# A change to a kernel

A Trainium2 kernel in raw Bass for eight cores. Each change is traced through the code before it is run; then its result is given, and at the end why.

## The inputs

From the reference program:

~~~python
kernel_name = 'mk_adaln_d1_jaxref_1024_30a9f1'
~~~

The reference program's inputs, by name, type and shape, before any split over the cores:

~~~text
L0_attn_x: float32 [8, 4096, 1024]
L0_attn_ln1_w: float32 [1024]
L0_attn_ln1_b: float32 [1024]
L0_attn_q_w: float32 [1024, 1024]
L0_attn_q_b: float32 [1024]
L0_attn_k_w: float32 [1024, 1024]
L0_attn_k_b: float32 [1024]
L0_attn_v_w: float32 [1024, 1024]
L0_attn_v_b: float32 [1024]
L0_attn_o_w: float32 [1024, 1024]
L0_attn_o_b: float32 [1024]
L0_attn_ln2_w: float32 [1024]
L0_attn_ln2_b: float32 [1024]
L0_attn_fc_w: float32 [4096, 1024]
L0_attn_fc_b: float32 [4096]
L0_attn_proj_w: float32 [1024, 4096]
L0_attn_proj_b: float32 [1024]
L0_ffn_w_gate: float32 [4096, 1024]
L0_ffn_w_up: float32 [4096, 1024]
L0_ffn_w_down: float32 [1024, 4096]
L0_c: float32 [8, 1024]
L0_wmod: float32 [1024, 6144]
~~~

## The kernel

This version passes the check below. Parts that the changes do not touch are left out, as marked.

~~~python
import numpy as np
import ml_dtypes
from contextlib import ExitStack
import concourse.bass as bass
import concourse.mybir as mybir
from concourse.bass_utils import run_bass_kernel_spmd
F32 = mybir.dt.float32
BF16 = mybir.dt.bfloat16
FP8 = mybir.dt.float8e4
I32 = mybir.dt.int32
AF = mybir.ActivationFunctionType
ALU = mybir.AluOpType
AX = mybir.AxisListType.X
D = 1024
H = 16
INNER = 4096
KC = D // 128
# ... lines 18 to 21 left out
def build_nc(ttot=TTOT):
    NX = ttot // CX
    NP = NX
    NT = ttot // 128
    nc = bass.Bass("TRN2", target_bir_lowering=False)
    dr = {}
    def din(name, shape, dt=F32):
        dr[name] = nc.dram_tensor(name, list(shape), dt, kind="ExternalInput").ap()
# ... lines 30 to 43 left out
    def dscr(name, shape, dt):
        return nc.dram_tensor(name, list(shape), dt, kind="Internal").ap()
# ... lines 46 to 49 left out
    scr_v = [dscr("scr_v0", [2, H, 128, 64], BF16), dscr("scr_v1", [2, H, 128, 64], BF16)]
# ... lines 51 to 54 left out
    BASE = 16512
    def at(name, kib, shape, dt=F32, extra=0):
        return nc.alloc_sbuf_tensor_at(name, list(shape), dt,
                                       offset=BASE + int(kib * 1024) + extra)
    def sem(name):
        return ctx.enter_context(nc.semaphore(name))
    def psal(name):
        return ctx.enter_context(nc.psum_tensor(name, [128, 512], F32))
    Wv = at("Wv", 0, [128, KC, D], BF16)
    Wk = at("Wk", 16, [128, KC, D], BF16)
    Wq = at("Wq", 32, [128, KC, D], BF16)
    Wo = at("Wo", 48, [128, KC, D], BF16)
# ... lines 67 to 71 left out
    Vg = at("Vg", 84, [128, 32, 64], BF16)
    Eb = [at("Eb%d" % i, 88 + i, [128, 512], BF16) for i in range(2)]
    Rb = [at("Rb%d" % i, 90 + 2 * i, [128, 512]) for i in range(2)]
    mask = at("mask_s", 94, [128, 512], BF16)
    xr = [at("xr%d" % j, 96 + 4 * j, [128, D]) for j in range(2)]
    xn = [at("xn%d" % j, 104 + 2 * j, [128, D], BF16) for j in range(2)]
    xnT = [at("xnT%d" % b, 108 + 4 * b, [128, KC, CX], BF16) for b in range(2)]
    FB = 229344 - 32768 - BASE
    hb = [at("hb%d" % i, 0, [128, D], extra=(FB + 24576, FB + 28672, 132 * 1024, 136 * 1024,
# ... lines 81 to 83 left out
    g1 = at("g1", 140, [128, D])
    sa = at("sa", 144, [128, D])
    vb = at("vb", 148, [128, D])
    obt = at("obt", 152, [128, D])
    Sm = [at("Sm%d" % i, 156 + i, [128, 512], BF16) for i in range(2)]
    rec = at("rec", 158, [128, 512])
# ... lines 90 to 97 stand in the diff
    x2r = [at("x2r%d" % i, (96, 100, 124, 128)[i], [128, D]) for i in range(4)]
    xn2 = [at("xn2_%d" % j, 104 + 2 * j, [128, D], BF16) for j in range(2)]
# ... lines 100 to 108 left out
    Uw = at("Uw", 0, [128, KC, INNER], FP8, extra=229344 - 32768 - BASE)
# ... lines 110 to 130 left out
    ident = sm("ident_s", [128, 128], BF16)
    ones64 = sm("ones64", [128, 64], BF16)
    onecol = sm("onecol", [128, 1])
    cfm = sm("cfm_s", [128, KC])
    siluc = sm("siluc", [128, KC])
    qb = sm("qb_s", [128, KC]); kb = sm("kb_s", [128, KC])
    ln1w = sm("ln1w_s", [128, KC]); ln1b = sm("ln1b_s", [128, KC])
    ln2w = sm("ln2w_s", [128, KC]); ln2b = sm("ln2b_s", [128, KC])
    fcb = sm("fcb_s", [128, 32])
# ... lines 140 to 143 left out
    mv = [sm("mv%d" % j, [128, 2]) for j in range(2)]
    mv2 = [sm("mv2_%d" % j, [128, 2]) for j in range(2)]
    va = [sm("va%d" % j, [128, 1]) for j in range(2)]
    rs = [sm("rs%d" % j, [128, 1]) for j in range(2)]
# ... lines 148 to 163 left out
    P = [psal("P%d" % i) for i in range(8)]
    TR = P[3][:, :].bitcast(BF16)
# ... lines 166 to 172 stand in the diff
    wv_in = sem("wv_in"); wk_in = sem("wk_in"); wq_in = sem("wq_in"); wo_in = sem("wo_in")
# ... lines 174 to 180 stand in the diff
    tr_mm = sem("tr_mm"); ev_out = sem("ev_out")
    v_mm = sem("v_mm"); v_out = sem("v_out"); v_st = sem("v_st"); vg_in = sem("vg_in")
    kq_mm = sem("kq_mm"); kq_act = sem("kq_act"); kq_out = sem("kq_out")
    kd_in = sem("kd_in"); qd_in = sem("qd_in")
    at_ln = sem("at_ln"); at_SA = sem("at_SA"); at_SB = sem("at_SB"); at_mask = sem("at_mask")
# ... lines 186 to 198 stand in the diff
    pj_mm = sem("pj_mm"); pj_t = sem("pj_t"); pj_g = sem("pj_g"); pj_out = sem("pj_out")
    xp_in = [sem("xp_in%d" % j) for j in range(2)]
# ... lines 201 to 208 left out
    u_in = [sem("u_in%d" % i) for i in range(4)]
# ... lines 210 to 236 stand in the diff
                xadd(("v", c, n), v_out, 4 * c + n + 1)
            elif c >= 2:
# ... lines 239 to 243 left out
    for u in range(16):
        xadd(("f", 0, u), gelu_out, 2 * u + 2)
        if u in OAFTER:
            n = OAFTER.index(u)
# ... lines 248 to 301 left out
    gsteps = {}
    for q in range(32):
        gsteps.setdefault(1 + q * (CM - 1) // 32, []).append(q)
    MODCOL = (2, 3, 4, 5)
    def bg_src(s):
        kind, w, b = s
        if kind == "mod":
            kc, hf = b // 2, b % 2
            c0 = MODCOL[w] * D + 512 * hf
# ... lines 311 to 318 left out
    def bg_parts(c):
# ... lines 320 to 323 left out
        elif c in MODC:
# ... lines 325 to 330 left out
    xtile = lambda i: dr["x"][128 * i:128 * (i + 1), :]
# ... lines 332 to 348 stand in the diff
                s.wait_ge(ln_t, j + 1)
                s.dma_start(out=xr[j][:], in_=xtile(2 + j)).then_inc(x_in[j], 16)
            def x2_load(i):
# ... lines 352 to 355 left out
                elif i < 4:
# ... lines 357 to 366 left out
            def v_store(c, j):
                s.wait_ge(v_out, 4 * c + 2 * j + 2)
                if c >= 2 and j == 0:
                    s.wait_ge(vg_in, 32 * (c - 1))
# ... lines 371 to 376 stand in the diff
                        s.dma_start(out=dst[64 * th:64 * th + 64, :].rearrange(
# ... lines 378 to 383 left out
            def pj_load(r):
                s.dma_start(out=PJ[:, 8 * r:8 * r + 8, :],
# ... lines 386 to 391 stand in the diff
                        s.dma_start(out=xr[j][:], in_=xtile(2 * (c + 2) + j)
                                    ).then_inc(x_in[j], 16)
                if c == NX - 2:
# ... lines 395 to 406 stand in the diff
                        s.dma_start(out=scr_mod[3 - m:4 - m, :], in_=gacc[m][0:1, :]
# ... lines 408 to 412 left out
                if c < NX:
                    s.wait_ge(kq_out, 8 * c + 4)
                    if c > 0:
                        s.wait_ge(at_SB, 4 * c)
# ... lines 417 to 426 left out
                if c > 0:
# ... lines 428 to 430 left out
                    for par in range(2):
                        for th in range(2):
                            s.dma_start(out=amid[(c - 1) % 2][64 * par:64 * par + 64, :,
# ... lines 434 to 459 stand in the diff
            pj_load(1)
            x2_store(NX - 1, 0)
            x2_store(NX - 1, 1)
            def bg_store(q):
                kind, w, b = bgflat[q]
                if kind == "tern":
# ... lines 466 to 482 left out
            def x1_load(i):
                s.wait_ge(x1_st[i % 2], 16 * (i // 2 + 1))
                if i < 4:
                    last = (2 * NP - 2) % 4
                    s.wait_ge(pj_out, 4 * NP if i in (last, last + 1) else 4 * (NP - 1))
# ... lines 488 to 491 left out
            for c in range(NP):
# ... lines 493 to 496 left out
                for j in range(2):
# ... lines 498 to 501 left out
                    s.dma_start(out=xp[j][:], in_=xtile(2 * c + j)).then_inc(xp_in[j], 16)
# ... lines 503 to 508 left out
                if c == NP - 1:
# ... lines 510 to 520 left out
                    s.wait_ge(fc_mm, 32 * NP)
# ... lines 522 to 560 left out
            for i in range(4):
# ... lines 562 to 570 stand in the diff
            def rstd(ag, agv, mvt, va_s, vav, vat, rst, rs_s):
                g.wait_ge(ag, agv)
                g.tensor_tensor(out=vat[:], in0=mvt[:, 1:2], in1=epsc[:], op=ALU.add
                                ).then_inc(va_s, 1)
                g.wait_ge(va_s, vav)
                g.tensor_tensor(out=rst[:], in0=vat[:], in1=halfc[:], op=ALU.pow
                                ).then_inc(rs_s, 1)
            ncast = [0]
            def cast_piece():
# ... lines 580 to 589 left out
                else:
                    r = m - 8
                    g.dma_start(out=scr_pj[256 * r:256 * (r + 1), :],
                                in_=dr["projT"][256 * r:256 * (r + 1), :]
                                ).then_inc(cast_done[m % 2], 16)
            def fca_piece(gr):
                g.dma_start(out=FCa[gr][:], in_=dr["fcT"][:, 512 * gr:512 * (gr + 1)].rearrange(
                    "(k p) m -> p k m", p=128)).then_inc(fca_in[gr], 16)
            g.wait_ge(init_done, 1)
            per = -(-24 // max(1, NX - 4))
            for c in range(-1, NX):
# ... lines 601 to 615 stand in the diff
                if c == NX - 3:
# ... lines 617 to 623 left out
                    fca_piece(3)
# ... lines 625 to 633 stand in the diff
            mb = [P[0], P[1], P[2], P[4]]
            for kc in range(KC):
                t.wait_ge(wm_in[kc % 3], 16 * (kc // 3 + 1))
                for n in range(4):
                    mm = t.matmul(out=mb[n][:], lhsT=siluc[:, kc:kc + 1].broadcast_to((128, 128)),
                                  rhs=wm[kc % 3][:, 512 * n:512 * (n + 1)],
                                  start=(kc == 0), stop=(kc == KC - 1))
                mm.then_inc(wm_used, 1)
# ... lines 642 to 649 left out
            def tr_x(c, r):
                if r == 0:
                    t.wait_ge(xn_out, 2 * c + 2)
                if 8 * c + 4 * r > 0:
                    t.wait_ge(ev_out, 8 * c + 4 * r)
                tr_half(xn, r).then_inc(tr_mm, 1)
            def tr_p(c, r):
                if r == 0:
                    t.wait_ge(xn2_out, 2 * c + 2)
                if c == 0 and r == 0:
                    t.wait_ge(ev_out, 8 * NX)
                else:
                    t.wait_ge(pev_out, 8 * c + 4 * r)
                for m in range(2):
                    if r == 0 and c == MODC[m] + 2:
                        t.wait_ge(mod_ev, 2 * m + 6)
                tr_half(xn2, r).then_inc(ptr_mm, 1)
# ... lines 667 to 672 left out
            def attn_S(a):
                c, st = a // 4, a % 4
                if st == 0:
                    t.wait_ge(kd_in, 64 * (c + 1))
                    t.wait_ge(qd_in, 64 * (c + 1))
                if a > 0:
                    t.wait_ge(at_mask, 2 * a)
                for gi in range(4):
                    g = 4 * st + gi
                    for th, bank, done in ((0, SA, at_SA), (1, SB, at_SB)):
                        mm = t.matmul(out=bank[:, 128 * gi:128 * (gi + 1)],
                                      lhsT=Kd[64 * th:64 * th + 64, g::16],
                                      rhs=Qd[64 * th:64 * th + 64, g::16],
                                      start=True, stop=True)
                        if gi == 3:
                            mm.then_inc(done, 1)
            def attn_ND(a):
# ... lines 690 to 699 left out
                if st == 0:
                    t.wait_ge(vg_in, 32 * (c + 1))
# ... lines 702 to 709 left out
            t.wait_ge(consts_in, 16 * NCONST)
            tr_x(0, 0)
            tr_x(0, 1)
            t.wait_ge(mod_out, 4)
            t.wait_ge(init_done, 1)
# ... lines 715 to 741 left out
            for c in range(NX):
                xt = xnT[c % 2]
# ... lines 744 to 761 stand in the diff
                        if c == 0 and n == 4:
                            t.wait_ge(wq_in, 16)
                        Wt = Wk if n < 4 else Wq
                        bank = xbank("kq", c, n)
# ... lines 766 to 773 left out
                    elif kind == "v":
                        if c == 0 and n == 0:
                            t.wait_ge(wv_in, 16)
                        bank = xbank("v", c, n)
                        j, hf = n // 2, n % 2
                        for kc in range(KC):
                            mm = t.matmul(out=bank[:], lhsT=xt[:, kc, 128 * j:128 * (j + 1)],
                                          rhs=Wv[:, kc, 512 * hf:512 * (hf + 1)],
                                          start=(kc == 0), stop=(kc == KC - 1))
# ... lines 783 to 789 stand in the diff
                            tr_p(0, (sl - 11) // 2)
                if c == CM:
                    t.wait_ge(gx_step, 32)
# ... lines 793 to 798 left out
            for u in range(16):
                a0 = 4 * (NX - 1)
# ... lines 801 to 826 left out
            for k, r in enumerate(PJPART):
                t.wait_ge(pj_in[r], 16)
                for u in range(4):
# ... lines 830 to 837 stand in the diff
                    fc_use(c, u, pbank("f", c, u))
                    if c == CS + 1 and u == 4:
                        t.wait_ge(sum_step, 1)
                        t.matmul(out=P[7][:, 0:3], lhsT=onecol[:].broadcast_to((128, 128)),
                                 rhs=ptot[:], start=True, stop=True).then_inc(sum_mm, 1)
                for m in range(2):
                    if c == MODC[m] + 1:
                        t.wait_ge(acc_step, 16 * (m + 1))
                        t.matmul(out=P[7][:], lhsT=onecol[:].broadcast_to((128, 128)),
                                 rhs=acc[:, 0:512], start=True, stop=True).then_inc(mod_mm, 1)
                        t.matmul(out=P[3][:], lhsT=onecol[:].broadcast_to((128, 128)),
# ... lines 849 to 862 left out
            t.wait_ge(pj_t, 4 * NP)
# ... lines 864 to 901 left out
        def _(v):
# ... lines 903 to 906 left out
            v.memset(halfc[:], -0.5).then_inc(init_done, 1)
            def ln_stats(i):
                c, j = i // 2, i % 2
                v.wait_ge(x_in[j], 16 * (c + 1))
                if c > 0:
                    v.wait_ge(ln_ag2, 2 * (c - 1) + j + 1)
                v.bn_stats(out=sts[j][:, 0, :], in_=xr[j][:, 0:512])
                v.bn_stats(out=sts[j][:, 1, :], in_=xr[j][:, 512:1024]).then_inc(ln_st, 1)
            def ln_aggr(i):
                j = i % 2
                v.wait_ge(ln_st, i + 1)
                if i >= 2:
                    v.wait_ge(ln_rs, i - 1)
                    v.wait_ge(ln_t, i - 1)
                v.bn_aggr(out=mv[j][:], in_=sts[j][:]).then_inc(ln_ag, 1)
            def ln_center(i):
                c, j = i // 2, i % 2
                if c >= 4:
                    v.wait_ge(*x2_stored(c - 4))
                v.wait_ge(ln_ag, i + 1)
                v.scalar_tensor_tensor(out=hbt(c, j)[:], in0=xr[j][:], scalar=mv[j][:, 0:1],
                                       in1=g1[:], op0=ALU.subtract, op1=ALU.mult
                                       ).then_inc(ln_t, 1)
            def ln_scale(i):
                c, j = i // 2, i % 2
                v.wait_ge(ln_rs, i + 1)
                v.wait_ge(ln_t, i + 1)
                v.scalar_tensor_tensor(out=hbt(c, j)[:], in0=hbt(c, j)[:], scalar=rs[j][:],
                                       in1=sa[:], op0=ALU.mult, op1=ALU.add).then_inc(ln_h, 1)
            def ln_stats2(i):
                c, j = i // 2, i % 2
                v.wait_ge(ln_h, i + 1)
                v.bn_stats(out=sts[j][:, 0, :], in_=hbt(c, j)[:, 0:512])
                v.bn_stats(out=sts[j][:, 1, :], in_=hbt(c, j)[:, 512:1024]).then_inc(ln_st2, 1)
            def ln_aggr2(i):
                j = i % 2
                v.wait_ge(ln_st2, i + 1)
                if i >= 2:
                    v.wait_ge(ln_nb, i - 1)
                v.bn_aggr(out=mv2[j][:], in_=sts[j][:]).then_inc(ln_ag2, 1)
            def ln_nbias(i):
                j = i % 2
                v.wait_ge(ln_rs2, i + 1)
                if i >= 2:
                    v.wait_ge(xn_out, i - 1)
                v.scalar_tensor_tensor(out=nb[j][:], in0=mv2[j][:, 0:1], scalar=-1.0,
                                       in1=rs2[j][:], op0=ALU.mult, op1=ALU.mult
                                       ).then_inc(ln_nb, 1)
            def p_obias(i):
                v.wait_ge(x2_in[i % 4], 16 * (i // 4 + 1))
                v.tensor_tensor(out=x2r[i % 4][:], in0=x2r[i % 4][:], in1=obt[:], op=ALU.add
                                ).then_inc(p_ob, 1)
            def p_stats(i):
                j = i % 2
                v.wait_ge(p_ob, i + 1)
                if i >= 2:
                    v.wait_ge(p_ag, i - 1)
                else:
                    v.wait_ge(ln_ag2, 2 * NX)
                v.bn_stats(out=sts[j][:, 0, :], in_=x2r[i % 4][:, 0:512])
                v.bn_stats(out=sts[j][:, 1, :], in_=x2r[i % 4][:, 512:1024]).then_inc(p_st, 1)
            def p_aggr(i):
                j = i % 2
                v.wait_ge(p_st, i + 1)
                if i >= 2:
                    v.wait_ge(p_nb, i - 1)
                else:
                    v.wait_ge(ln_t, 2 * NX)
                v.bn_aggr(out=mv[j][:], in_=sts[j][:]).then_inc(p_ag, 1)
            def p_nbias(i):
                j = i % 2
                v.wait_ge(p_rs, i + 1)
# ... lines 979 to 981 left out
                    v.wait_ge(xn_out, 2 * NX)
# ... lines 983 to 1009 stand in the diff
                j, n = i // 2, i % 2
                v.wait_ge(v_mm, 4 * c + i + 1)
                if c > 0 and i == 0:
                    v.wait_ge(v_st, 32 * c)
                v.tensor_tensor(out=Vst[j][:, 512 * n:512 * (n + 1)],
                                in0=XB[xidx[("v", c, i)] % 3][:],
                                in1=vb[:, 512 * n:512 * (n + 1)], op=ALU.add).then_inc(v_out, 1)
            def elu(c, k):
                U = 8 * c + k
                st = Kst if k < 4 else Qst
                if c > 0 and k == 0:
                    v.wait_ge(kd_in, 64 * c)
                if c > 0 and k == 4:
                    v.wait_ge(qd_in, 64 * c)
                v.wait_ge(kq_act, 2 * U + 2)
                kk = 2 * (k % 4)
                v.scalar_tensor_tensor(
                    out=st[:, kk:kk + 2, :].rearrange("p a t -> p (a t)"),
                    in0=Eb[U % 2][:], scalar=1.0, in1=Rb[U % 2][:],
                    op0=ALU.min, op1=ALU.add).then_inc(kq_out, 1)
            def masks(a):
                if a >= 1:
                    v.wait_ge(at_nd, a)
                v.wait_ge(at_SA, a + 1)
                v.tensor_tensor(out=Sm[0][:], in0=SA[:], in1=mask[:], op=ALU.mult
                                ).then_inc(at_mask, 1)
                v.wait_ge(at_SB, a + 1)
                v.tensor_tensor(out=Sm[1][:], in0=SB[:], in1=mask[:], op=ALU.mult
                                ).then_inc(at_mask, 1)
            def quotient(a):
# ... lines 1040 to 1055 left out
            def o_evac(c, i):
                j, n = i // 2, i % 2
                v.wait_ge(o_mm, 4 * c + i + 1)
                if i % 2 == 0:
                    v.wait_ge(xn_out, 2 * c + j + 1)
                hh = hbt(c, j)[:, 512 * n:512 * (n + 1)]
                v.tensor_tensor(out=hh, in0=XB[xidx[("o", c, i)] % 3][:], in1=hh, op=ALU.add
                                ).then_inc(o_out, 1)
# ... lines 1064 to 1076 stand in the diff
                for hf in range(2):
                    hs = slice(512 * hf, 512 * (hf + 1))
                    v.scalar_tensor_tensor(out=gsc[0][:], in0=dst[:, hs], scalar=-1.0,
                                           in1=dst[:, hs], op0=ALU.mult, op1=ALU.max
                                           ).then_inc(mod_fix, 1)
                    v.tensor_scalar(out=gsc[1][:], in0=dst[:, hs], scalar1=0.0, scalar2=2.0,
                                    op0=ALU.is_ge, op1=ALU.mult).then_inc(mod_fix, 1)
                    v.wait_ge(mod_fix, f0 + 4 * hf + 2)
                    v.tensor_scalar(out=gsc[0][:], in0=gsc[0][:], scalar1=0.25, scalar2=None,
                                    op0=ALU.max).then_inc(mod_fix, 1)
                    v.wait_ge(mod_fix, f0 + 4 * hf + 3)
                    v.scalar_tensor_tensor(out=dst[:, hs], in0=gsc[1][:], scalar=-1.0,
                                           in1=gsc[0][:], op0=ALU.add, op1=ALU.mult
                                           ).then_inc(mod_fix, 1)
                    v.wait_ge(mod_fix, f0 + 4 * hf + 4)
            for c in range(NX):
                nxt = c + 1 < NX
                att = c > 0
# ... lines 1095 to 1170 stand in the diff
                        v.tensor_copy(out=gacc[n // 2][:, 512 * (n % 2):512 * (n % 2) + 512],
                                      in_=XB[xidx[("m", 0, n)] % 3][:]).then_inc(mod_ev, 1)
# ... lines 1173 to 1175 left out
            a0 = 4 * (NX - 1)
            masks(a0)
            for st in range(4):
                quotient(a0 + st)
# ... lines 1180 to 1185 stand in the diff
                p_stats(i)
            for i in range(2, 4):
# ... lines 1188 to 1195 stand in the diff
                src = prep[q % 3]
                if kind == "mod":
                    kc, hf = b // 2, b % 2
                    k = 16 * (w - 1) + b
                    dst = acc[:, 512 * hf:512 * (hf + 1)]
                    if b < 2:
# ... lines 1202 to 1204 left out
                        v.tensor_scalar(out=dst, in0=src[:], scalar1=siluc[:, 0:1], scalar2=None,
# ... lines 1206 to 1213 left out
                elif kind == "stat":
                    v.tensor_reduce(out=psums[:, 64 * w + b:64 * w + b + 1], in_=src[:], axis=AX,
                                    op=ALU.add, apply_absolute_value=True).then_inc(prep_used, 1)
# ... lines 1217 to 1225 left out
                                    op0=ALU.min, op1=ALU.max, saturate=False
                                    ).then_inc(prep_used, 1)
# ... lines 1228 to 1234 stand in the diff
                j, n = u // 2, u % 2
                k = 4 * c + u
# ... lines 1237 to 1240 left out
                v.wait_ge(x2pb, i + 1)
# ... lines 1242 to 1248 stand in the diff
                v.wait_ge(xp_in[j], 16 * (c + 1))
                v.tensor_tensor(out=xp[j][:, hs], in0=xs, in1=xp[j][:, hs], op=ALU.add
                                ).then_inc(pj_out, 1)
            def mod_finish(m):
                for hf, bank in enumerate((P[7], P[3])):
                    hs = slice(512 * hf, 512 * (hf + 1))
                    v.wait_ge(mod_mm, 2 * m + 4)
                    v.tensor_scalar(out=acc[:, hs], in0=bank[:], scalar1=float(m - 1),
                                    scalar2=None, op0=ALU.add).then_inc(mod_ev, 1)
                v.wait_ge(mod_ev, 2 * m + 4)
                v.sem_inc(mod_fix, 1)
            def f_ln(i):
# ... lines 1261 to 1263 left out
                if i > 0:
                    v.wait_ge(f_ag, i)
                else:
                    v.wait_ge(p_ag, 2 * NP)
                v.bn_stats(out=sts[0][:, 0, :], in_=xs[:, 0:512])
                v.bn_stats(out=sts[0][:, 1, :], in_=xs[:, 512:1024]).then_inc(f_st, 1)
                v.wait_ge(f_st, i + 1)
                if i > 0:
                    v.wait_ge(f_t, 2 * i)
                else:
                    v.wait_ge(p_nb, 2 * NP)
                v.bn_aggr(out=mv[0][:], in_=sts[0][:]).then_inc(f_ag, 1)
                v.wait_ge(f_ag, i + 1)
                if i > 0:
                    v.wait_ge(f_xq, i)
                else:
                    v.wait_ge(fb_in, 48)
                    v.wait_ge(ptr_mm, 2 * NP)
                v.scalar_tensor_tensor(out=h2[:], in0=xs[:], scalar=mv[0][:, 0:1], in1=cb1[:],
                                       op0=ALU.subtract, op1=ALU.mult).then_inc(f_t, 1)
            def f_ln2(i):
                b = i % 2
                v.wait_ge(f_rs, i + 1)
                v.wait_ge(f_t, 2 * i + 1)
                v.scalar_tensor_tensor(out=h2[:], in0=h2[:], scalar=rs[0][:], in1=sbt[:],
                                       op0=ALU.mult, op1=ALU.add).then_inc(f_t, 1)
# ... lines 1290 to 1305 left out
                v.tensor_scalar(out=h2[:], in0=h2[:], scalar1=fs_[:], scalar2=MAGIC,
                                op0=ALU.mult, op1=ALU.add).then_inc(f_q, 1)
            for c in range(NP):
                parts = bg_parts(c)
                i0, i1 = 2 * (c + 1), 2 * (c + 1) + 1
                nxt = c + 1 < NP
# ... lines 1312 to 1351 left out
                if c == CS:
                    v.wait_ge(prep_used, bgbase[c + 1])
                    v.tensor_reduce(out=ptot[:], in_=psums[:, :].rearrange("p (w b) -> p w b", w=3),
                                    axis=AX, op=ALU.add).then_inc(sum_step, 1)
            def p_block(i, n):
# ... lines 1357 to 1361 left out
                if k == 0:
                    v.wait_ge(pj_mm, 4 * NP)
                v.tensor_tensor(out=pb_[:, 512 * n:512 * (n + 1)], in0=sg[k % 2][:],
                                in1=(P[2], P[4])[n % 2][:], op=ALU.mult).then_inc(f_p, 1)
# ... lines 1366 to 1389 left out
            def p_round(i, q):
                pp = pb_[:, 1024 * q:1024 * (q + 1)]
                v.tensor_scalar(out=pp, in0=pp, scalar1=pfac[:], scalar2=MAGIC,
                                op0=ALU.mult, op1=ALU.add).then_inc(f_pr, 1)
            def d_evac(i, n):
# ... lines 1395 to 1399 left out
                else:
                    v.wait_ge(pev_out, 8 * NP)
# ... lines 1402 to 1408 left out
            for i in range(NT + 1):
                if i < NT:
                    for n in range(8):
                        p_block(i, n)
                        p_max(i, n)
                        if i + 1 < NT:
                            if n == 2:
                                f_ln(i + 1)
                            elif n == 4:
# ... lines 1418 to 1421 left out
                if i > 0:
                    d_evac(i - 1, 0)
# ... lines 1424 to 1432 stand in the diff
                if c > 0:
# ... lines 1434 to 1436 left out
            def xn2_tile(i):
# ... lines 1438 to 1444 left out
                a.activation(out=xn2[j][:], in_=x2r[i % 4][:], func=AF.Identity, bias=nb[j][:],
                             scale=rs[j][:]).then_inc(xn2_out, 1)
# ... lines 1447 to 1465 left out
            def exp_relu(c, k):
                U = 8 * c + k
                bank = XB[xidx[("kq", c, k)] % 3]
                bt = kb if k < 4 else qb
                if U >= 2:
                    a.wait_ge(kq_out, U - 1)
                a.wait_ge(kq_mm, 16 * c + 2 * k + 2)
                for half in range(2):
                    fb = 2 * (k % 4) + half
                    hs = slice(CX * half, CX * half + CX)
                    a.activation(out=Eb[U % 2][:, hs], in_=bank[:, hs], func=AF.Exp,
                                 bias=bt[:, fb:fb + 1])
                    a.activation(out=Rb[U % 2][:, hs], in_=bank[:, hs], func=AF.Relu,
                                 bias=bt[:, fb:fb + 1]).then_inc(kq_act, 1)
            def evac4(c, r):
                for kc in range(4 * r, 4 * r + 4):
                    if c < NX:
                        evac(c, kc)
                    else:
                        evac_p(0, kc)
# ... lines 1486 to 1488 left out
            evac4(0, 0)
            evac4(0, 1)
            for c in range(NX):
                a0 = 4 * (c - 1)
                exp_relu(c, 0)
                exp_relu(c, 1)
                exp_relu(c, 2)
# ... lines 1496 to 1518 stand in the diff
                    if c == 0:
# ... lines 1520 to 1525 left out
                    for b in range(2):
                        oc = FCORD[2 * u + b]
                        a.activation(out=hid[:, (oc + 16) % 32, :], in_=bank[:, CX * b:CX * b + CX],
                                     func=AF.Gelu, bias=fcb[:, oc:oc + 1]).then_inc(gelu_out, 1)
# ... lines 1530 to 1545 left out
            for j in range(2):
                a.wait_ge(x1_st[j], 16 * NP)
            for i in range(NT):
                for n in range(8):
# ... lines 1550 to 1553 left out
                    else:
                        a.wait_ge(pj_out, 4 * NP)
# ... lines 1556 to 1568 left out
def _host_inputs(inputs, b, ttot):
# ... lines 1570 to 1577 left out
    mask = (p == q).astype(ml_dtypes.bfloat16)
# ... lines 1579 to 1603 left out
~~~

## The check

Each version is built for the chip and then run in the instruction-level simulator with its race detector on. The run must end, and the outputs must be finite and agree with the reference within bounds. A version can fail by a data race, a semaphore race, a deadlock, NaN or inf, wrong values, a read of memory that it has not written, or a refusal by the build. The simulator fills memory that was never written with NaN and refuses most reads of bytes that still belong to an earlier tile. The race detector takes semaphore waits and drains, with what follows from them, as order. Queue order serves between TensorE's matmuls and transposes, except in the row-tile case below; on another engine it does not order a compute instruction's write after an earlier compute instruction's read, whatever the distance. It also counts as data races, when nothing orders them, two engines on one PSUM bank and 32-partition quadrant, reads included; two matmuls from different row tiles of one tiling mode into one bank and quadrant; and two Pool instructions in which different Q7 cores both read or both write the same 16 partitions, the cores being counted from each operand's start partition. A wait on an engine's compute instruction covers its earlier compute instructions. Most reads of SBUF or PSUM bytes last written under another tensor's name are refused, padding included.

## Change 1, to the kernel above

~~~diff
--- before.py
+++ after.py
@@ -90,8 +90,8 @@
     amidB = at("amidB", 164, [128, H, 128], BF16)
     amid = [at("amid%d" % b, 168 - 8 * b, [128, KC, CX], BF16) for b in range(2)]
     gacc = [at("gacc%d" % i, 0, [128, D], extra=FB + 4096 * i) for i in range(2)]
-    gring = [at("gring%d" % i, 0, [128, 512], extra=FB + 8192 + 2048 * i) for i in range(2)]
-    gsc = [at("gsc%d" % i, 0, [128, 512], extra=FB + 12288 + 2048 * i) for i in range(2)]
+    gring = [at("gring%d" % i, 0, [128, 512], extra=FB + 8192 + 2048 * i) for i in range(4)]
+    gsc = [at("gsc%d" % i, 0, [128, 512], extra=FB + 16384 + 2048 * i) for i in range(2)]
     FCb = [at("FCb%d" % g, 8 * g, [128, KC, 512], BF16) for g in range(4)]
     FCa = [at("FCa%d" % g, 0, [128, KC, 512], BF16, extra=FB + 8192 * g) for g in range(4)]
     PJ = at("PJ", 32, [128, 32, D], BF16)
@@ -166,7 +166,7 @@
     XB = [P[0], P[1], P[2]]
     SA, SB, NUM, DEN = P[4], P[5], P[6], P[7]
     PB = [P[4], P[5], P[6], P[0], P[1], P[2]]
-    consts_in = sem("consts_in"); vbob_in = sem("vbob_in"); init_done = sem("init_done")
+    consts_in = sem("consts_in"); cfm_in = sem("cfm_in"); vbob_in = sem("vbob_in"); init_done = sem("init_done")
     silu_done = sem("silu_done")
     wm_in = [sem("wm_in%d" % i) for i in range(3)]
     wm_used = sem("wm_used"); mod_out = sem("mod_out")
@@ -174,7 +174,7 @@
     fca_in = [sem("fca_in%d" % i) for i in range(4)]
     cast_done = [sem("cast_done%d" % i) for i in range(2)]
     x_in = [sem("x_in%d" % j) for j in range(2)]
-    ln_st = sem("ln_st"); ln_ag = sem("ln_ag"); ln_va = sem("ln_va"); ln_rs = sem("ln_rs")
+    ln_st = sem("ln_st"); ln_ag = sem("ln_ag"); va_out = sem("va_out"); ln_rs = sem("ln_rs")
     ln_t = sem("ln_t"); ln_h = sem("ln_h"); ln_nb = sem("ln_nb")
     ln_st2 = sem("ln_st2"); ln_ag2 = sem("ln_ag2"); ln_rs2 = sem("ln_rs2")
     xn_out = sem("xn_out")
@@ -186,13 +186,12 @@
     at_den = sem("at_den"); at_nd = sem("at_nd"); at_rec = sem("at_rec"); at_num = sem("at_num")
     am_in = [sem("am_in%d" % b) for b in range(2)]; o_mm = sem("o_mm"); o_out = sem("o_out")
     x2_st = [sem("x2_st%d" % i) for i in range(4)]
-    gx_in = [sem("gx_in%d" % i) for i in range(2)]
-    gx_step = sem("gx_step"); gat_in = sem("gat_in")
+    gx_in = [sem("gx_in%d" % i) for i in range(4)]
+    gx_step = sem("gx_step"); rows_in = sem("rows_in")
     fcb_in = [sem("fcb_in%d" % i) for i in range(4)]
     pj_in = [sem("pj_in%d" % i) for i in range(4)]
     x2_in = [sem("x2_in%d" % i) for i in range(4)]
-    pb_in = sem("pb_in")
-    p_ob = sem("p_ob"); p_st = sem("p_st"); p_ag = sem("p_ag"); p_va = sem("p_va"); p_rs = sem("p_rs")
+    p_ob = sem("p_ob"); p_st = sem("p_st"); p_ag = sem("p_ag"); p_rs = sem("p_rs")
     p_nb = sem("p_nb"); xn2_out = sem("xn2_out"); x2pb = sem("x2pb")
     ptr_mm = sem("ptr_mm"); pev_out = sem("pev_out")
     fc_mm = sem("fc_mm"); gelu_out = sem("gelu_out")
@@ -210,27 +209,32 @@
     d_in = sem("d_in")
     x1_in = [sem("x1_in%d" % i) for i in range(4)]
     out_st = [sem("out_st%d" % i) for i in range(4)]
-    f_st = sem("f_st"); f_ag = sem("f_ag"); f_va = sem("f_va"); f_rs = sem("f_rs")
+    f_st = sem("f_st"); f_ag = sem("f_ag"); f_rs = sem("f_rs")
     f_t = sem("f_t"); f_sc = sem("f_sc"); f_q = sem("f_q"); f_xq = sem("f_xq")
     f_xqT = [sem("f_xqT%d" % b) for b in range(2)]
     f_g = sem("f_g"); f_u = sem("f_u"); f_sg = sem("f_sg"); f_p = sem("f_p")
     f_mx = sem("f_mx"); f_M = sem("f_M"); f_pr = sem("f_pr"); f_pq = sem("f_pq")
     f_pT = [sem("f_pT%d" % q) for q in range(4)]; f_d = sem("f_d"); f_y = sem("f_y")
     f_o = sem("f_o")
-    NCONST = 10
-    SLOTS = ("kq", "v", "kq", "o", "kq", "v", "kq", "o",
+    NCONST = 9
+    SLOTS = ("kq", "v", "kq", "kq", "o", "v", "kq", "o",
              "kq", "kq", "v", "o", "kq", "kq", "v", "o")
+    SLOTS0 = ("kq",) * 4 + ("v",) * 4 + ("kq",) * 4
+    SAT = (4, 7, 9, 12)
+    NAT = (7, 9, 12, 14)
     CM = NX - 4
     xuse = []
     xidx = {}
     def xadd(key, rel, val):
         xidx[key] = len(xuse)
         xuse.append((rel, val))
-    def slot_number(sl):
-        return SLOTS[:sl].count(SLOTS[sl])
+    def slots(c):
+        return SLOTS0 if c == 0 else SLOTS
+    def slot_number(c, sl):
+        return slots(c)[:sl].count(slots(c)[sl])
     for c in range(NX):
-        for sl, kind in enumerate(SLOTS):
-            n = slot_number(sl)
+        for sl, kind in enumerate(slots(c)):
+            n = slot_number(c, sl)
             if kind == "kq":
                 xadd(("kq", c, n), kq_act, 16 * c + 2 * n + 2)
             elif kind == "v":
@@ -332,17 +336,20 @@
     with nc.Block() as block:
         @block.sync
         def _(s):
-            for j in range(2):
-                s.dma_start(out=xr[j][:], in_=xtile(j)).then_inc(x_in[j], 16)
-            for t, nm in ((cfm, "cfm"), (ident, "ident"), (mask, "mask"), (qb, "qb_f"),
-                          (kb, "kb_f"), (ln1w, "ln1w_f"), (ln1b, "ln1b_f"), (ln2w, "ln2w_f"),
-                          (ln2b, "ln2b_f"), (fcb, "fcb_f")):
-                s.dma_start(out=t[:], in_=dr[nm]).then_inc(consts_in, 16)
+            s.dma_start(out=cfm[:], in_=dr["cfm"]).then_inc(cfm_in, 16)
             for kc in range(KC):
                 if kc >= 3:
                     s.wait_ge(wm_used, kc - 2)
                 s.dma_start(out=wm[kc % 3][:], in_=dr["wmod"][128 * kc:128 * (kc + 1), 0:2 * D]
                             ).then_inc(wm_in[kc % 3], 16)
+                if kc == 2:
+                    for j in range(2):
+                        s.dma_start(out=xr[j][:], in_=xtile(j)).then_inc(x_in[j], 16)
+                if kc == 4:
+                    for t, nm in ((ident, "ident"), (mask, "mask"), (qb, "qb_f"),
+                                  (kb, "kb_f"), (ln1w, "ln1w_f"), (ln1b, "ln1b_f"),
+                                  (ln2w, "ln2w_f"), (ln2b, "ln2b_f"), (fcb, "fcb_f")):
+                        s.dma_start(out=t[:], in_=dr[nm]).then_inc(consts_in, 16)
             s.dma_start(out=vb[:], in_=dr["vb_r"].partition_broadcast(128)).then_inc(vbob_in, 16)
             s.dma_start(out=obt[:], in_=dr["ob_r"].partition_broadcast(128)).then_inc(vbob_in, 16)
             for j in range(2):
@@ -371,6 +378,11 @@
                 s.dma_start(out=scr_v[c % 2][j].rearrange("h t e -> t h e"),
                             in_=Vst[j][:, :].rearrange("t (h e) -> t h e", h=H)
                             ).then_inc(v_st, 16)
+            def v_load(c):
+                s.wait_ge(v_st, 32 * (c + 1))
+                for j in range(2):
+                    s.dma_start(out=Vg[:, 16 * j:16 * j + 16, :], in_=scr_v[c % 2][j].rearrange(
+                        "h (t g) e -> (h t) g e", t=8)).then_inc(vg_in, 16)
             def head_split(dst, st, done):
                 for par in range(2):
                     for th in range(2):
@@ -386,6 +398,11 @@
                             in_=scr_pj[1024 * r:1024 * (r + 1), :].rearrange(
                                 "(k p) m -> p k m", p=128)).then_inc(pj_in[r], 16)
             for c in range(NX + 1):
+                if c == NX:
+                    s.wait_ge(at_SB, 4 * NX)
+                    pj_load(2)
+                if 0 < c < NX:
+                    v_load(c - 1)
                 if c + 2 < NX:
                     for j in range(2):
                         s.wait_ge(ln_t, 2 * (c + 1) + j + 1)
@@ -395,12 +412,12 @@
                     x2_load(0)
                     x2_load(1)
                 for q in gsteps.get(c, ()):
-                    if q >= 2:
-                        s.wait_ge(gx_step, q - 1)
+                    if q >= 4:
+                        s.wait_ge(gx_step, q - 3)
                     kc, hf = q % 16 // 2, q % 2
                     c0 = (2, 5)[q // 16] * D + 512 * hf
-                    s.dma_start(out=gring[q % 2][:], in_=dr["wmod"][
-                        128 * kc:128 * (kc + 1), c0:c0 + 512]).then_inc(gx_in[q % 2], 16)
+                    s.dma_start(out=gring[q % 4][:], in_=dr["wmod"][
+                        128 * kc:128 * (kc + 1), c0:c0 + 512]).then_inc(gx_in[q % 4], 16)
                 if c == CM + 1:
                     for m in range(2):
                         s.wait_ge(mod_fix, 8 * m + 8)
@@ -434,26 +451,21 @@
                                                               128 * th:128 * th + 128],
                                         in_=amidB[64 * th:64 * th + 64, par::2, :]
                                         ).then_inc(am_in[(c - 1) % 2], 16)
-                if c < NX:
-                    s.wait_ge(v_st, 32 * (c + 1))
-                    for j in range(2):
-                        s.dma_start(out=Vg[:, 16 * j:16 * j + 16, :], in_=scr_v[c % 2][j].rearrange(
-                            "h (t g) e -> (h t) g e", t=8)).then_inc(vg_in, 16)
                 if c >= 2:
                     x2_store(c - 2, 1)
                 if c == NX - 1:
+                    v_load(c)
                     fcb_load(0)
                     fcb_load(1)
                     s.wait_ge(kq_mm, 16 * NX)
                     pj_load(0)
                     s.dma_start(out=pbt[:], in_=dr["pb_r"].partition_broadcast(128)
-                                ).then_inc(pb_in, 16)
+                                ).then_inc(rows_in, 16)
                 if c == NX:
-                    pj_load(2)
                     pj_load(3)
                     s.wait_ge(row_st, 32)
                     s.dma_start(out=gat[:], in_=scr_mod[3:4, :].partition_broadcast(128)
-                                ).then_inc(gat_in, 16)
+                                ).then_inc(rows_in, 16)
                     x2_load(2)
                     x2_load(3)
             s.wait_ge(o_mm, 4 * NX)
@@ -562,9 +574,13 @@
                 s.wait_ge(out_st[i], 16 * (NT // 4))
         @block.gpsimd
         def _(g):
-            wl = ((Wv, "vT", wv_in), (Wk, "kT", wk_in), (Wq, "qT", wq_in), (Wo, "oT", wo_in))
+            wl = ((Wk, "kT", wk_in), (Wv, "vT", wv_in), (Wq, "qT", wq_in), (Wo, "oT", wo_in))
             for k, (t, nm, sm_) in enumerate(wl):
-                if k >= 2:
+                if k == 0:
+                    g.wait_ge(wm_used, 4)
+                elif k == 1:
+                    g.wait_ge(wm_used, 6)
+                else:
                     g.wait_ge(wl[k - 2][2], 16)
                 g.dma_start(out=t[:], in_=dr[nm].rearrange("(k p) m -> p k m", p=128)
                             ).then_inc(sm_, 16)
@@ -601,15 +617,15 @@
                 if c + 1 < NX:
                     for j in range(2):
                         i = 2 * (c + 1) + j
-                        rstd(ln_ag, i + 1, mv[j], ln_va, 2 * (2 * (c + 1)) + j + 1, va[j],
+                        rstd(ln_ag, i + 1, mv[j], va_out, 2 * (2 * (c + 1)) + j + 1, va[j],
                              rs[j], ln_rs)
                     for j in range(2):
                         i = 2 * (c + 1) + j
-                        rstd(ln_ag2, i + 1, mv2[j], ln_va, 2 * (2 * (c + 1)) + 2 + j + 1, va[j],
+                        rstd(ln_ag2, i + 1, mv2[j], va_out, 2 * (2 * (c + 1)) + 2 + j + 1, va[j],
                              rs2[j], ln_rs2)
                 else:
                     for j in range(2):
-                        rstd(p_ag, j + 1, mv[j], p_va, j + 1, va[j], rs[j], p_rs)
+                        rstd(p_ag, j + 1, mv[j], va_out, 4 * NX + j + 1, va[j], rs[j], p_rs)
                 if 0 <= c < NX - 4:
                     for _ in range(per):
                         cast_piece()
@@ -625,9 +641,9 @@
             for c in range(1, NP):
                 for j in range(2):
                     i = 2 * c + j
-                    rstd(p_ag, i + 1, mv[j], p_va, i + 1, va[j], rs[j], p_rs)
+                    rstd(p_ag, i + 1, mv[j], va_out, 4 * NX + i + 1, va[j], rs[j], p_rs)
             for i in range(NT):
-                rstd(f_ag, i + 1, mv[0], f_va, i + 1, va[0], rs[0], f_rs)
+                rstd(f_ag, i + 1, mv[0], va_out, 4 * NX + 2 * NP + i + 1, va[0], rs[0], f_rs)
         @block.tensor
         def _(t):
             t.wait_ge(silu_done, 1)
@@ -744,18 +760,14 @@
                 t.wait_ge(ev_out, 8 * c + 8)
                 if c == 2:
                     t.wait_ge(wo_in, 16)
-                for sl, kind in enumerate(SLOTS):
-                    n = slot_number(sl)
+                for sl, kind in enumerate(slots(c)):
+                    n = slot_number(c, sl)
                     if c > 0:
                         a0 = 4 * (c - 1)
-                        if sl == 3:
-                            attn_S(a0)
-                        elif sl in (6, 9, 11):
-                            m = (6, 9, 11).index(sl)
-                            attn_ND(a0 + m)
-                            attn_S(a0 + m + 1)
-                        elif sl == 14:
-                            attn_ND(a0 + 3)
+                        if sl in NAT:
+                            attn_ND(a0 + NAT.index(sl))
+                        if sl in SAT:
+                            attn_S(a0 + SAT.index(sl))
                     if kind == "kq":
                         if c == 0 and n == 0:
                             t.wait_ge(wk_in, 16)
@@ -783,7 +795,10 @@
                         mm.then_inc(v_mm, 1)
                     elif c >= 2:
                         o_use(c - 2, n)
-                    if sl in (11, 13):
+                    back = sl - len(slots(c))
+                    if c == 0 and back in (-3, -1):
+                        tr_x(1, (back + 3) // 2)
+                    elif c > 0 and sl in (11, 13):
                         if c + 1 < NX:
                             tr_x(c + 1, (sl - 11) // 2)
                         else:
@@ -830,8 +845,8 @@
                     mm = pj_mms(0, u, banks[u], range(8 * r, 8 * r + 8), 0, 15)
                     if k == 3:
                         mm.then_inc(pj_mm, 1)
-                if k in (2, 3):
-                    tr_p(1, k - 2)
+                        if u in (0, 2):
+                            tr_p(1, u // 2)
             for c in range(1, NP):
                 t.wait_ge(pev_out, 8 * c + 8)
                 for u in range(16):
@@ -983,27 +998,30 @@
                 v.scalar_tensor_tensor(out=nb[j][:], in0=mv[j][:, 0:1], scalar=-1.0,
                                        in1=rs[j][:], op0=ALU.mult, op1=ALU.mult
                                        ).then_inc(p_nb, 1)
-            v.wait_ge(wm_used, KC)
-            for n, b in enumerate((P[0], P[1])):
-                v.tensor_copy(out=sa[:, 512 * n:512 * (n + 1)], in_=b[:]).then_inc(mod_out, 1)
-            for n, b in enumerate((P[2], P[4])):
-                v.tensor_scalar(out=g1[:, 512 * n:512 * (n + 1)], in0=b[:], scalar1=1.0,
-                                scalar2=None, op0=ALU.add).then_inc(mod_out, 1)
-            v.wait_ge(mod_out, 4)
             for i in range(2):
                 ln_stats(i)
             for i in range(2):
                 ln_aggr(i)
-            for i in range(2):
-                ln_center(i)
-            for i in range(2):
-                ln_scale(i)
-            for i in range(2):
-                ln_stats2(i)
-            for i in range(2):
-                ln_aggr2(i)
-            for i in range(2):
-                ln_nbias(i)
+            v.wait_ge(wm_used, KC)
+            for n, b in enumerate((P[2], P[4])):
+                v.tensor_scalar(out=g1[:, 512 * n:512 * (n + 1)], in0=b[:], scalar1=1.0,
+                                scalar2=None, op0=ALU.add).then_inc(mod_out, 1)
+            v.wait_ge(mod_out, 2)
+            ln_center(0)
+            for n, b in enumerate((P[0], P[1])):
+                v.tensor_copy(out=sa[:, 512 * n:512 * (n + 1)], in_=b[:]).then_inc(mod_out, 1)
+            v.wait_ge(mod_out, 4)
+            ln_scale(0)
+            ln_center(1)
+            ln_stats2(0)
+            ln_aggr2(0)
+            ln_scale(1)
+            ln_nbias(0)
+            ln_stats2(1)
+            ln_aggr2(1)
+            ln_nbias(1)
+            for i in range(2, 4):
+                ln_stats(i)
             v.wait_ge(consts_in, 16 * NCONST)
             v.wait_ge(vbob_in, 32)
             def v_evac(c, i):
@@ -1064,13 +1082,13 @@
             def ga_step(q):
                 kc, hf = q % 16 // 2, q % 2
                 dst = gacc[q // 16][:, 512 * hf:512 * (hf + 1)]
-                v.wait_ge(gx_in[q % 2], 16 * (q // 2 + 1))
+                v.wait_ge(gx_in[q % 4], 16 * (q // 4 + 1))
                 if q % 16 < 2:
-                    v.tensor_scalar(out=dst, in0=gring[q % 2][:], scalar1=siluc[:, 0:1],
+                    v.tensor_scalar(out=dst, in0=gring[q % 4][:], scalar1=siluc[:, 0:1],
                                     scalar2=None, op0=ALU.mult).then_inc(gx_step, 1)
                 else:
                     v.wait_ge(gx_step, q - 1)
-                    v.scalar_tensor_tensor(out=dst, in0=gring[q % 2][:],
+                    v.scalar_tensor_tensor(out=dst, in0=gring[q % 4][:],
                                            scalar=siluc[:, kc:kc + 1], in1=dst, op0=ALU.mult,
                                            op1=ALU.add).then_inc(gx_step, 1)
             def signed(dst, f0):
@@ -1095,76 +1113,77 @@
                 o2 = c >= 2
                 a0 = 4 * (c - 1)
                 i0, i1 = 2 * (c + 1), 2 * (c + 1) + 1
-                if nxt:
-                    ln_stats(i0)
-                else:
+                if not nxt:
                     p_obias(0)
                     p_obias(1)
+                    p_stats(0)
+                    p_stats(1)
+                    p_aggr(0)
+                    p_aggr(1)
+                else:
+                    ln_aggr(i0)
+                    ln_aggr(i1)
                 elu(c, 0)
                 if nxt:
-                    ln_stats(i1)
-                else:
-                    p_stats(0)
-                    p_stats(1)
+                    ln_center(i0)
                 v_evac(c, 0)
                 if nxt:
-                    ln_aggr(i0)
-                    ln_aggr(i1)
-                else:
-                    p_aggr(0)
-                    p_aggr(1)
+                    ln_center(i1)
                 elu(c, 1)
                 if nxt:
-                    ln_center(i0)
-                    ln_center(i1)
+                    ln_scale(i0)
+                elu(c, 2)
                 if att:
                     masks(a0)
+                if nxt:
+                    ln_scale(i1)
                 if o2:
                     o_evac(c - 2, 0)
                 if nxt:
-                    ln_scale(i0)
-                elu(c, 2)
+                    ln_stats2(i0)
+                v_evac(c, 1)
                 if nxt:
-                    ln_scale(i1)
-                v_evac(c, 1)
+                    ln_stats2(i1)
                 if att:
+                    masks(a0 + 1)
                     quotient(a0)
-                    masks(a0 + 1)
+                elu(c, 3)
                 if nxt:
-                    ln_stats2(i0)
-                elu(c, 3)
+                    ln_aggr2(i0)
+                    ln_aggr2(i1)
                 if o2:
                     o_evac(c - 2, 1)
                 if nxt:
-                    ln_stats2(i1)
-                    ln_aggr2(i0)
-                    ln_aggr2(i1)
-                elu(c, 4)
-                if nxt:
                     ln_nbias(i0)
                     ln_nbias(i1)
                 else:
                     p_nbias(0)
                     p_nbias(1)
                 if att:
+                    masks(a0 + 2)
+                elu(c, 4)
+                if att:
                     quotient(a0 + 1)
-                    masks(a0 + 2)
                 elu(c, 5)
                 v_evac(c, 2)
-                if att:
-                    quotient(a0 + 2)
-                    masks(a0 + 3)
+                for q in gsteps.get(c, ()):
+                    ga_step(q)
                 if o2:
                     o_evac(c - 2, 2)
+                if att:
+                    masks(a0 + 3)
+                    quotient(a0 + 2)
                 elu(c, 6)
                 elu(c, 7)
                 v_evac(c, 3)
-                for q in gsteps.get(c, ()):
-                    ga_step(q)
+                if c + 2 < NX:
+                    ln_stats(2 * (c + 2))
                 if att:
                     quotient(a0 + 3)
                 if o2:
                     o_evac(c - 2, 3)
+                if c + 2 < NX:
+                    ln_stats(2 * (c + 2) + 1)
                 if c == CM:
                     for n in range(4):
                         v.wait_ge(mod_mm, n + 1)
@@ -1180,6 +1199,8 @@
                 if st < 3:
                     masks(a0 + st + 1)
                 o_evac(NX - 2, st)
+            for i in range(4):
+                o_evac(NX - 1, i)
             for i in range(2, 4):
                 p_obias(i)
             for i in range(2, 4):
@@ -1188,8 +1209,6 @@
                 p_aggr(i)
             for i in range(2, 4):
                 p_nbias(i)
-            for i in range(4):
-                o_evac(NX - 1, i)
             def bg_step(q):
                 kind, w, b = bgflat[q]
                 v.wait_ge(prep_in[q % 3], 16 * (q // 3 + 1))
@@ -1228,7 +1247,7 @@
             def x2_pb(i):
                 v.wait_ge(xn2_out, i + 1)
                 if i == 0:
-                    v.wait_ge(pb_in, 16)
+                    v.wait_ge(rows_in, 32)
                 v.tensor_tensor(out=x2r[i % 4][:], in0=x2r[i % 4][:], in1=pbt[:], op=ALU.add
                                 ).then_inc(x2pb, 1)
             def pj_evac(c, u):
@@ -1242,7 +1261,7 @@
                 v.wait_ge(pj_mm, k + 1)
                 v.tensor_tensor(out=xs, in0=bank[:], in1=xs, op=ALU.add).then_inc(pj_t, 1)
                 if k == 0:
-                    v.wait_ge(gat_in, 16)
+                    v.wait_ge(rows_in, 32)
                 v.wait_ge(pj_t, k + 1)
                 v.tensor_tensor(out=xs, in0=xs, in1=gat[:, hs], op=ALU.mult).then_inc(pj_g, 1)
                 v.wait_ge(pj_g, k + 1)
@@ -1424,9 +1443,10 @@
                     d_evac(i - 1, 1)
         @block.scalar
         def _(a):
-            a.wait_ge(consts_in, 16 * NCONST)
+            a.wait_ge(cfm_in, 16)
             a.preload_act_table_set("silu_and_others")
             a.activation(out=siluc[:], in_=cfm[:], func=AF.Silu).then_inc(silu_done, 1)
+            a.wait_ge(consts_in, 16 * NCONST)
             def xn_tile(i):
                 c, j = i // 2, i % 2
                 a.wait_ge(ln_nb, i + 1)
@@ -1496,23 +1516,24 @@
                 if c > 0:
                     recip(a0)
                 exp_relu(c, 3)
-                exp_relu(c, 4)
                 if c > 0:
                     recip(a0 + 1)
-                exp_relu(c, 5)
+                exp_relu(c, 4)
                 for j in range(2):
                     if c + 1 < NX:
                         xn_tile(2 * (c + 1) + j)
                     else:
                         xn2_tile(j)
+                    if j == 0:
+                        exp_relu(c, 5)
                 if c > 0:
                     recip(a0 + 2)
+                evac4(c + 1, 0)
                 exp_relu(c, 6)
-                evac4(c + 1, 0)
                 exp_relu(c, 7)
+                evac4(c + 1, 1)
                 if c > 0:
                     recip(a0 + 3)
-                evac4(c + 1, 1)
             a.preload_act_table_set("gelu_and_others")
             for c in range(NP):
                 for u in range(16):
~~~

### Trace

**1. Hunks in order.**
- gring grows to 4 slots (FB+8192..16384); gsc moves to FB+16384..20480.
- New semaphores cfm_in, va_out, rows_in; gx_in grows to 4; ln_va, p_va, f_va, pb_in, gat_in go.
- NCONST is 9. SLOTS is reordered; SLOTS0 (12 slots) serves chunk 0; SAT and NAT place attention.
- Sync: cfm first, x after kc 2, constants after kc 4; v_load moves to the start of the next iteration; pj_load(2) moves behind at_SB; gring indexing becomes q % 4.
- Pool: Wk first, weights behind wm_used; rstd counts on va_out.
- Tensor: chunk loop over slots(c); transposes of chunk 1 at back -3 and -1; tr_p(1, ·) inside part k == 3.
- Vector: prologue reordered, ln_stats a chunk ahead, loop body reordered, o_evac(NX-1) before p_obias(2).
- Scalar: cfm_in wait, recip, xn_tile and evac4 reordered.

**2. gring and gsc.** Could slot reuse race? The load of q waits `s.wait_ge(gx_step, q - 3)`, so q = 4 waits for 1 (step 0 done) and q = 31 for 28 (step 27, same slot 3). ga_step waits 16*(q//4+1): 16 for q = 0, 128 for q = 31. This matches one load per slot in flight. gsc now lies in FCa[2]'s bytes (FB+16384..24576). `signed` serves the mod rows made at c == CM = NX-4; the visible Pool block at c == NX-3 follows rstd on ln_ag2 of chunk NX-2, which Vector increments in iteration NX-3. Lines 617 to 623 are left out, but that wait precedes them.

**3. Constants.** The constant list now holds ident, mask, qb, kb, ln1w, ln1b, ln2w, ln2b and fcb: nine, equal to NCONST. cfm has its own wait before Silu. The constants are issued at kc = 4 after wm_used 2, which needs siluc and hence only cfm. No cycle there.

**4. va_out.** LN chunk k gives 4k+1..4k+4, ending at 4*NX. The p values run 4*NX+1..4*NX+2*NP, and the f values continue from 4*NX+2*NP+1. All increments are Pool's, in program order, so every value is unique.

**5. rows_in.** pbt and gat each add 16, and both consumers wait for 32, the full sum. An intermediate count cannot satisfy either wait.

**6. Vector prologue.** g1 takes mod_out 1 and 2, and `v.wait_ge(mod_out, 2)` precedes ln_center(0). sa takes 3 and 4, waited before ln_scale(0). ln_stats2(0) rewrites sts[0] after ln_center(0) waited ln_ag 1, so the aggregate's read is done. ln_stats(2) waits ln_ag2 1 and x_in[0] 32; sync's load waits only ln_t 1. Closed.

**7. v_load.** For chunk c it runs at the start of sync iteration c+1, and for NX-1 inside iteration NX-1. It waits v_st 32*(c+1). In program order it still follows the previous attention's amid stores in sync. Chunk c-1's attention in PE iteration c waits vg_in 32*c, which the first lines of sync iteration c supply.

**8. XB rotation for chunk 0.** Uses are numbered by `xidx[key] = len(xuse)`, and readers take `XB[xidx[...] % 3]`. With SLOTS0 the numbers are:
- 0..3 = kq0..kq3,
- 4..7 = v0..v3,
- 8..11 = kq4..kq7.

Banks: kq3 (3) shares with kq0; v0 (4) with kq1; v1 (5) with kq2; v2 (6) with kq3; v3 (7) with v0; kq4 (8) with v1; kq5 (9) with v2; kq6 (10) with v3. The release recorded for v2 is `xadd(("v", c, n), v_out, 4 * c + n + 1)`: v_out 3.

**9. Does Vector's order in chunk 0 agree with that?** With att and o2 false, Vector's XB-related order is elu0, v0, elu1, elu2, v1, elu3, elu4, elu5, v2, elu6, elu7, v3. Tracing forward:
- kq0, kq1, kq2 fill three free banks. Scalar exp0 and exp1 need no kq_out. kq3 enters after exp0.
- v0 enters after exp1. Vector does elu0 and v_evac 0 (v_out 1).
- exp2 needs kq_out 1, then elu1 and elu2 go; v1 enters after exp2; v_evac 1 gives v_out 2.
- exp3 needs kq_out 2, so it runs; v2 (use 6) enters P[0]; v3 (use 7) enters P[1] after v_out 1.
- kq4 (use 8) enters P[2] after v_out 2. elu3 and exp4 run, then elu4.
- kq5 (use 9) needs P[0], which holds v2 until v_out reaches 3.

**10. Is v_out 3 reachable?** It is the increment of `v_evac(c, 2)`, whose place in the new body is directly behind `elu(c, 5)`. elu(0, 5) waits `v.wait_ge(kq_act, 2 * U + 2)` = 12. Scalar raises kq_act to 11 and 12 only in exp_relu(0, 5), which first waits `a.wait_ge(kq_mm, 16 * c + 2 * k + 2)` = 12. The sixth kq group supplies that, and that group is kq5, whose bank is not released. Thus kq5 waits for v2's evacuation, v2's evacuation waits behind elu5 in Vector's in-order queue, elu5 waits for exp5, and exp5 waits for kq5. PE cannot go on, since later groups stand behind kq5.

**11. Can something break the cycle?** The body of xbank is left out, but it is called as `bank = xbank("kq", c, n)`, and the xuse pairs of semaphore and value are recorded as bank releases. Vector reads v2 from the same P[0] by the printed expression, so a bank taken without the wait would be overwritten while unread, which is no pass either. The chunk loop prints no c == 0 variant of Vector's order. The Trainium skill's PSUM page puts two engines on one bank and quadrant at the same time in collision; here that wait is required already because v2 would be overwritten while unread. Nothing breaks the cycle.

**12. Chunks c >= 2 in SLOTS.** kq5 (slot 9) shares with kq3 (slot 6), which exp3 releases; v2 (slot 10) shares with o1 (slot 7), evacuated before elu4. o2 (slot 11) shares with kq4. That order agrees, so the conflict belongs to SLOTS0.

**13. Remaining places.** pj_load(2) waits at_SB 4*NX, after v_load(NX-1) has drained v_st; the unprinted buffers at 64..84 KiB are not named here. tr_p(1, ·) waits on xn2_out and pev_out; the Scalar lines that feed it are left out. All of these come after chunk 0.

**14. Weighing.** The circular wait of steps 9 and 10 is met in the first chunk, on every schedule: Tensor holds kq5 for v_out 3, Vector holds v_evac(0, 2) behind elu(0, 5), Scalar waits for kq_mm 12. No earlier race was found in the prologue. The forecast is a deadlock.

Verdict before the run: it deadlocks (chance of passing: 4 in 100).

### Result

The version deadlocked.

~~~text
DeadlockException: Deadlock detected!
simulate(): machine quiescent with 5 timeline(s) still parked — deadlock:
  Core 0: DVE waits for ACT, ACT waits for PE, PE waits for DVE.
  Core 0: DVE is stuck at I-22490 (EventSemaphore, just before kernel.py:1044): kq_act (Sem140) is 10 and must be >= 12. ACT I-29856 (Activation, kernel.py:1498) would add 1, but comes 2 instructions after I-29854, where ACT is stuck; 245 more instructions would add to it.
  Core 0: ACT is stuck at I-29854 (EventSemaphore, just before kernel.py:1496): kq_mm (Sem139) is 10 and must be >= 12. PE I-3593 (Matmult, kernel.py:781) would add 1, but comes 8 instructions after I-3585, where PE is stuck; 245 more instructions would add to it.
  Core 0: PE is stuck at I-3585 (EventSemaphore, just before kernel.py:781): v_out (Sem136) is 2 and must be >= 3. DVE I-22493 (TensorTensor, kernel.py:1032) would add 1, but comes 3 instructions after I-22490, where DVE is stuck; 61 more instructions would add to it.
  Core 0: PL is stuck at I-2869 (EventSemaphore, just before kernel.py:589): ln_ag (Sem123) is 4 and must be >= 5. DVE I-22511 (BNStatsAggregate, kernel.py:936) would add 1, but comes 21 instructions after I-22490, where DVE is stuck; 27 more instructions would add to it.
  Core 0: SP is stuck at I-235 (EventSemaphore, just before kernel.py:389): kq_out (Sem141) is 5 and must be >= 8. DVE I-22491 (TensorScalarPtr, kernel.py:1044) would add 1, but comes 1 instruction after I-22490, where DVE is stuck; 122 more instructions would add to it.
~~~

## Trying a fix

Steps 9 and 10 found it: DVE at kq_act 10 of 12, ACT at kq_mm 10 of 12, PE at v_out 2 of 3. The same slip repeats: kq6 needs v3 out, yet v_evac(0, 3) follows elu(0, 6). Chunk 0 needs both evacuations before elu(0, 4).

~~~diff
--- before.py
+++ after.py
@@ -1162,9 +1162,13 @@
                 if att:
                     masks(a0 + 2)
+                else:
+                    v_evac(c, 2)
+                    v_evac(c, 3)
                 elu(c, 4)
                 if att:
                     quotient(a0 + 1)
                 elu(c, 5)
-                v_evac(c, 2)
+                if att:
+                    v_evac(c, 2)
                 for q in gsteps.get(c, ()):
                     ga_step(q)
@@ -1176,5 +1180,6 @@
                 elu(c, 6)
                 elu(c, 7)
-                v_evac(c, 3)
+                if att:
+                    v_evac(c, 3)
                 if c + 2 < NX:
                     ln_stats(2 * (c + 2))
~~~

v2 waits only for exp3 and v3 only for v0, so both evacuations finish before kq5 and kq6 ask for their banks. The v_out numbering stays 1 to 4. Later chunks keep their order, and a walk over SLOTS, SAT and NAT found no cycle. The remaining risk is a second fault hidden behind chunk 0: gsc inside FCa[2], the earlier pj_load(2), or the tail's tr_p calls, whose partner lines are left out. Chance of passing: 80 in 100.

The patched version passed the check.

The run confirms that the patched order gets through chunk 0 and leaves no fault in the simulator; it was not run on a chip. The patch cures the cycle and keeps `SLOTS0`; elu(0, 4) and elu(0, 5) now stand behind both evacuations. "before elu(0, 4)" is too strict: v2 must precede elu(0, 5), v3 elu(0, 6). "v3 only for v0" omits PE's queue, in which v3 stands behind v2, and kq5 may ask before v2 is out; it then waits. No hunk was tested alone.

## Why change 1 failed

The deciding rule comes from the code: each queue runs in order, and a bank's reuse waits for its reader. Before the change the pair `elu(c, 5)`, `v_evac(c, 2)` was safe, because chunk 0's interleaved order gave kq5 the bank of v1, evacuated before elu 3.

A chip would hang as well (not run): the Trainium skill's "Debugging Trainium Hangs" names unsatisfiable semaphore waits as a cause.

The trace in hindsight. The forecast was right. Step 10 decided it, and the message prints its ring. Steps 8 and 9 prepared it with the bank numbering and Vector's order.

Step 11 rested on the left-out body of xbank; the message settles that PE does wait there for the evacuation. Step 2's ordering of gsc against the FCa loads and step 13's buffers and Scalar lines also rest on left-out code. No message names those, though the patched version keeps those edits and passes. Step 12 spoke only of chunks from 2; chunk 1 has no o uses and its order also agrees. No second fault showed.

To carry over. When the order in which one engine fills a rotating set of PSUM banks changes, or the order in which another engine evacuates them, number the uses, find which evacuation frees each bank, and check that the evacuating engine's in-order queue reaches it without first needing the group that waits for that bank or one behind it in the filling engine's queue.
